# A change to a kernel

A Trainium2 kernel in raw Bass. Each change is traced through the code before it is run; then its result is given, and at the end why.

## The inputs

From the reference program:

~~~python
kernel_name = 'mk_adj_resnorm_d4_adj_r2_2a14a9'
~~~

The reference program's inputs, by name, type and shape:

~~~text
x: float32 [16, 512, 64]
adj: float32 [16, 512, 512]
nodemask: bool [16, 512]
L0_gnn_W1: float32 [64, 128]
L0_gnn_b1: float32 [128]
L0_gnn_W2: float32 [128, 64]
L0_gnn_b2: float32 [64]
L1_gnn_kernel: float32 [64, 64]
L2_gnn_gamma: float32 [64]
L2_gnn_beta: float32 [64]
L2_gnn_W: float32 [64, 64]
L2_gnn_b: float32 [64]
L3_gnn_W1: float32 [64, 64]
L3_gnn_b1: float32 [64]
L3_gnn_W2: float32 [64, 64]
L3_gnn_b2: float32 [64]
L3_gnn_W_ih: float32 [192, 64]
L3_gnn_b_ih: float32 [192]
L3_gnn_W_hh: float32 [192, 64]
L3_gnn_b_hh: float32 [192]
~~~

## The kernel

This version passes the check below. Parts that the changes do not touch are left out, as marked.

~~~python
from contextlib import ExitStack
import concourse.bass as bass
from concourse import mybir
ALU = mybir.AluOpType
ACT = mybir.ActivationFunctionType
DT = mybir.dt
F32, F16, BF16, U16, I16, I32, U8 = DT.float32, DT.float16, DT.bfloat16, DT.uint16, DT.int16, DT.int32, DT.uint8
B, N, C, H = 16, 512, 64, 128
P = 128
NT = N // P
PAIRS = B // 2
G = 16
# ... lines 13 to 15 left out
K = 6
# ... lines 17 to 21 left out
GROUPS = C // 8
STEEP = 64.0
MASKS = 2 * NT - 1
DEEP = 4
UNITS = K * GROUPS
PER_TILE = UNITS // NT
TURNS = K + K // 2
# ... lines 29 to 53 left out
def hold(eng, sem, value, passed):
    eng.wait_ge(sem, value)
    eng.sem_inc(passed, 1)
def half(g, h):
    return [(q, g * SLOTS + q, g) for q in range(h * SLOTS // 2, (h + 1) * SLOTS // 2)]
def build(nc, x_in, adj_in, mask_in, w0a, b0a, w0b, b0b, k1, gamma, beta, w2, b2,
          w3a, b3a, w3b, b3b, w_ih, b_ih, w_hh, b_hh, out):
    ctx = ExitStack()
    with ctx:
        def sb(name, shape, dt):
            return ctx.enter_context(nc.sbuf_tensor(name, shape, dt))
        def sem(name):
            return ctx.enter_context(nc.semaphore(name))
        parts_d = nc.dram_tensor("parts_d", [3, B, C, N], BF16, kind="Internal").ap()
        adjt_d = nc.dram_tensor("adjt_d", [B, P, NT, N], BF16, kind="Internal").ap()
# ... lines 69 to 79 stand in the diff
        k1_s = sb("k1_s", [C, C], F32)
        rank_t = sb("rank_t", [P, NT, B, C], F16)
# ... lines 82 to 90 left out
        with ExitStack() as bank_ctx:
            ring = [bank_ctx.enter_context(nc.psum_tensor(f"ring{i}", [P, 512], F32)) for i in range(2)]
# ... lines 93 to 100 stand in the diff
            def ss(name, shape, dt):
                return sort_ctx.enter_context(nc.sbuf_tensor(name, shape, dt))
# ... lines 103 to 120 left out
        def sb(name, shape, dt):
            return first_ctx.enter_context(nc.sbuf_tensor(name, shape, dt))
        eye = sb("eye", [P, NT, N], BF16)
        upper = sb("upper", [P, N], BF16)
        group_end = sb("group_end", [P, G, C], F16)
# ... lines 126 to 132 stand in the diff
        iota_m = sb("iota_m", [P, 2], I32)
# ... lines 134 to 143 stand in the diff
        adj_l = sb("adj_l", [P, NT, N], BF16)
        neigh_t = sb("neigh_t", [P, NT, N], BF16)
# ... lines 146 to 148 left out
        small_u = sb("small_u", [P, 4, NT], U16)
        mult3 = sb("mult3", [P, NT, 3], U16)
        low3 = sb("low3", [P, NT, 3], U16)
        frac3 = sb("frac3", [P, NT, 3], U16)
# ... lines 153 to 176 stand in the diff
        stats = sb("stats", [P, NT, 6], F32)
        moments = sb("moments", [P, NT, 2], F32)
        inv = sb("inv", [P, 2, NT], F32)
        first_ctx.close()
        sb = outer
# ... lines 182 to 204 left out
        last_dev = sb("last_dev", [P, B, NT], F32)
        names = """x_loaded w_loaded const cdone xT_ps xT_ev step_done stay_done swap_ready swap_used parts_ready
# ... lines 207 to 213 stand in the diff
            gate_ps rz_ready cand_ready new_ready graph_done last_var last_dev_ready tile_done""".split()
        S = {n: sem(n) for n in names}
        adjs_in = [sem(f"adjs_in{q}") for q in range(SLOTS)]
        block = ctx.enter_context(nc.Block())
        flat = "p a b -> p (a b)"
        def xb(b):
            return x_all[:, :, b, :]
        @block.sync
# ... lines 222 to 228 stand in the diff
                             (b3a_s[:, :], b3a.rearrange("(c o) -> c o", o=1)), (w3b_s[0:C, :], w3b),
                             (w3b_s[C:C + 1, :], b3b.rearrange("(o c) -> o c", o=1)),
# ... lines 231 to 234 left out
                sp.dma_start(dst, src).then_inc(S["w_loaded"], 16)
            for s in range(3):
                sp.wait_ge(S["parts_ready"], s + 1)
                for h in range(2):
                    sp.dma_start(parts_d[s].rearrange("(a h) c n -> h c a n", h=2)[h], parts[C * h:C * h + C, s]).then_inc(S["parts_out"], 16)
            def load_adj(b):
                sp.dma_start(adj_f[:, :, :], adj_in[b].rearrange("(t p) n -> p t n", p=P)).then_inc(S["adj_loaded"], 16)
            sp.wait_ge(S["parts_out"], 96)
            load_adj(0)
            def body(b, look):
                if look is not None:
# ... lines 246 to 248 left out
                    for q in range(4):
                        for s in range(3):
                            sp.dma_start(table[32 * q:32 * q + 32, s, :, 16 * q:16 * q + 16],
                                         parts_d[s, look].rearrange("(g q) (a e) -> q a g e", q=4, e=16)[q]).then_inc(S["table_in"], 16)
                    hold(sp, S["adj_out"], 16 * look + 16, S["sp_passed"])
                    sp.dma_start(adj_l[:, :, :], adjt_d[look]).then_inc(S["adjl_in"], 16)
                if b is not None:
# ... lines 256 to 262 stand in the diff
            body(1, 0)
            with sp.Fori(2, B - 1) as b:
# ... lines 265 to 267 left out
            sp.wait_ge(S["l1_done"], 1)
            with sp.Fori(0, B // SLOTS) as g0:
                b0 = g0 * SLOTS
                for q in range(SLOTS):
                    b = b0 + q
                    hold(sp, S["graph_done"], b + 1, S["sp_passed"])
                    sp.dma_start(adj_s[q][:, :, :], adjt_d[b]).then_inc(adjs_in[q], 16)
            for t in range(NT):
                sp.wait_ge(S["tile_done"], t + 1)
                sp.dma_start(out.rearrange("b (t p) c -> t p b c", p=P)[t], x_all[:, t]).then_inc(S["out_done"], 16)
            sp.wait_ge(S["out_done"], 64)
        @block.gpsimd
        def _(g):
            n = [0]
            def made(ins):
                ins.then_inc(S["const"], 1)
                n[0] += 1
            def here():
                g.wait_ge(S["const"], n[0])
            made(g.memset(ident[:, :], 0.0))
            made(g.iota(place[:, :], [[1, N]], base=0, channel_multiplier=0, allow_small_or_imprecise_dtypes=True))
            made(g.memset(ones_row[:, :], 1.0))
            here()
            made(g.affine_select(out=ident[:, :], in_=ident[:, :], compare_op=ALU.not_equal, fill=1.0, base=0,
# ... lines 292 to 297 stand in the diff
            g.drain().then_inc(S["cdone"], 1)
            g.wait_ge(S["parts_out"], 96)
# ... lines 300 to 308 stand in the diff
            made(g.memset(below[:, :, :, (G - 1) * C:], 1.0))
            made(g.memset(one_u[:, :], 1.0))
            made(g.iota(group_end[:, :, :], [[SPAN, G], [0, C]], base=SPAN, channel_multiplier=0, allow_small_or_imprecise_dtypes=True))
            made(g.iota(half_id[:, :, :, :], [[1, 2], [2, G], [0, C]], base=0, channel_multiplier=0, allow_small_or_imprecise_dtypes=True))
            made(g.iota(group_tag[:, :, :], [[1024, G], [0, C]], base=0, channel_multiplier=0, allow_small_or_imprecise_dtypes=True))
# ... lines 314 to 327 left out
            made(g.affine_select(out=sel_a2, in_=sel_a2, compare_op=ALU.is_ge, fill=0.0, base=31,
                                 pattern=[[-1, C * 32]], channel_multiplier=32))
            made(g.affine_select(out=sel_a[:, :], in_=sel_a[:, :], compare_op=ALU.is_ge, fill=0.0, base=31 - C * 32,
                                 pattern=[[-1, C * 32]], channel_multiplier=32))
            made(g.affine_select(out=sel_b[:, :], in_=sel_b[:, :], compare_op=ALU.is_ge, fill=0.0, base=15,
                                 pattern=[[-1, P * 16]], channel_multiplier=16))
            made(g.affine_select(out=sum16[:, :], in_=sum16[:, :], compare_op=ALU.is_ge, fill=0.0, base=15,
# ... lines 335 to 340 stand in the diff
            g.drain().then_inc(S["cdone"], 1)
        @block.tensor
        def _(pe):
            mm, tp = nc.tensor.matmul, nc.tensor.transpose
# ... lines 345 to 363 left out
            def turn_adj(b):
                for j in range(NT):
                    for i in range(NT):
                        if j == 0:
                            pe.wait_ge(S["adjb_ready"], NT * b + i + 1)
# ... lines 369 to 372 left out
            def graph(b, l):
                pe.wait_ge(S["neighT_ready"], b + 1)
                for i in range(NT):
                    for j in range(NT):
                        ins = mm(nb_sum[:, i:i + 1], neigh_t[:, j, P * i:P * i + P], ones_b[:, :], start=(j == 0), stop=(j == NT - 1))
# ... lines 378 to 383 stand in the diff
                        ins = mm(ring[i % 2][:, P * j:N], neigh_t[:, j, P * i:P * i + P], upper[:, 0:N - P * j], start=(j == 0), stop=(j == NT - 1))
                    ins.then_inc(S["cnt_ps"], 1)
                    if l is not None and i in (1, 2):
# ... lines 387 to 410 left out
            def spread(l, u):
                k, g8 = divmod(u, GROUPS)
                at, row = 32 * 8 * g8, (k % 2) * C + 8 * g8
                if u:
                    pe.wait_ge(S["near_ready"], UNITS * l + u)
                mm(bcast[:, 2, :], sel_b[:, 16 * row:16 * row + P], idx_bt[:, k // 2, :], start=True, stop=True).then_inc(S["place_ps"], 1)
                if u:
                    pe.wait_ge(S["hot_ready"], UNITS * l + u)
                mm(bcast[:, 0, :], sel_a[:, at:at + P], idx_t[:, k, :], start=True, stop=True)
                mm(bcast[:, 1, :], sel_a[:, at + P:at + 2 * P], idx_t[:, k, :], start=True, stop=True).then_inc(S["bc_ps"], 1)
            def lookup(l, u):
                k, g8 = divmod(u, GROUPS)
                if u == 0:
                    pe.wait_ge(S["table_in"], 192 * l + 192)
                pe.wait_ge(S["hot_ready"], UNITS * l + u + 1)
                if u >= 2:
                    pe.wait_ge(S["prod_ready"], UNITS * l + u - 1)
                for h in range(2):
                    for s in range(3):
# ... lines 430 to 449 stand in the diff
                    ins = mm(ring[0][:, C * i:C * i + C], ones_row[:, :], b0b_s[:, :], start=False, stop=True)
                ins.then_inc(S["y_ps"], 1)
                hold(pe, S["x1_ready"], l + 1, S["pe_passed"])
                for i in range(NT):
                    ins = tp(ring[1][0:C, P * i:P * i + P], pre[:, i, :], ident[:, :])
                ins.then_inc(S["fx_ps"], 1)
                pe.wait_ge(S["fx_ev"], 2 * l + 2)
# ... lines 457 to 461 left out
                for i in range(NT):
                    for j in range(NT):
                        for s in range(3):
                            ins = mm(ring[1][:, C * i:C * i + C], adj_l[:, j, P * i:P * i + P], split3[:, s, j, :],
                                     start=(j == 0 and s == 0), stop=(j == NT - 1 and s == 2))
                    ins.then_inc(S["g_ps"], 1)
            def body(b, l, more=True):
# ... lines 469 to 485 stand in the diff
                    lookup(l, 0)
# ... lines 487 to 495 stand in the diff
                        if b is not None and i + 1 < NT and q % 2 == 1:
                            chunk(b, i + 1, q // 2)
                        if l is not None:
# ... lines 499 to 508 stand in the diff
                        pe.wait_ge(S["cw_ev"], NT * CW * b + NT * CW)
                    dense(l)
                if b is not None:
                    if more:
                        turn_adj(b + 1)
                    pe.wait_ge(S["idx_ready"], b + 1)
                    if more:
                        pe.wait_ge(S["adjT_ev"], NT * b + 2 * NT)
                    for u in range(TURNS):
# ... lines 518 to 525 stand in the diff
            body(0, None)
            with pe.Fori(1, B - 1) as b:
                body(b, b - 1)
            body(B - 1, B - 2, more=False)
# ... lines 530 to 542 left out
            mm(bank[2][C:C + 1, 0, 0:C], bn_s[:, 3:4], w2_s[:, :], start=True, stop=True).then_inc(S["b2f_ps"], 1)
# ... lines 544 to 548 left out
            def stage(new, old):
# ... lines 550 to 552 left out
                for q, b, g in old:
                    hold(pe, S["ht_ev"], b + 1, S["pe_passed"])
                    mm(bank[q][0:C, 0, :], w3a_s[:, :], cur_t[q][0:C, :], start=True, stop=True).then_inc(S["m1_ps"], 1)
# ... lines 556 to 583 left out
                for q, b, g in old:
                    pe.wait_ge(S["msg_ev"], b + 1)
                    for i in range(NT):
                        dst = bank[q][:, i // 2, 256 * (i % 2):256 * (i % 2) + 256]
# ... lines 588 to 598 left out
        def _(act):
            run = nc.scalar.activation
            for t in range(1, NT, 2):
                act.dma_start(x_all[:, t], x_in.rearrange("b (t p) c -> t p b c", p=P)[t]).then_inc(S["x_loaded"], 16)
# ... lines 603 to 609 stand in the diff
            stays = 0
            for n, (p, r, d, m, at) in enumerate(steps):
                if r:
                    act.wait_ge(S["step_done"], n)
                    wait(act, S["stay_done"], stays)
                    for src, dst in zip(staying(keys[n % 2], p, d), staying(keys[1 - n % 2], p, d)):
# ... lines 616 to 619 left out
            for e, (p, r, d, m, at) in enumerate(reversed(steps)):
                if e >= 2:
                    act.wait_ge(S["swap_used"], e - 1)
                run(swap[:, e % 2, 0:PAIRS * m * p], swapped[:, at:at + PAIRS * m * p], ACT.Copy).then_inc(S["swap_ready"], 1)
            for a in range(PAIRS):
                act.wait_ge(S["rankT_ps"], a + 1)
                run(rank_t[:, :, 2 * a:2 * a + 2, :].rearrange("p t b c -> p t (b c)"),
                    ring[a % 2][:, :].rearrange("p (t q) -> p t q", t=NT), ACT.Copy).then_inc(S["rankT_ev"], 1)
            def convert(b):
# ... lines 629 to 633 left out
                for i in range(NT):
                    run(adj_b[:, i, :], adj_f[:, i, :], ACT.Copy, accum_out=rowsum[:, b, i:i + 1]).then_inc(S["adjb_ready"], 1)
                if not (isinstance(b, int) and b == 0):
                    act.wait_ge(S["adj_out"], 16 * b)
                for j in range(NT):
                    act.wait_ge(S["adjT_ps"], NT * b + j + 1)
                    run(adj_t[:, j, :], bcast[:, j % 2, :].bitcast(BF16)[:, 0:N], ACT.Copy).then_inc(S["adjT_ev"], 1)
            def chunk(b, i, n):
# ... lines 642 to 648 left out
                dst = cnt2[:, i % 2, 512 * n:512 * n + 512] if n < 2 else words[:, n // 2, 512 * (n % 2):512 * (n % 2) + 512]
                run(dst, ring[u % 2][:, :], ACT.Copy).then_inc(S["cw_ev"], 1)
            def mask(b, i, h, k):
                if k == 0:
                    act.wait_ge(S["limit_ready"], b + 1)
                    act.wait_ge(S["cw_ev"], NT * CW * b + CW * i + 2)
                    wait(act, S["mask_used"], 2 * (NT * b + i - 1) + h + 1)
# ... lines 656 to 660 left out
            def spread(l, u):
                act.wait_ge(S["place_ps"], UNITS * l + u + 1)
                if u >= DEEP:
                    act.wait_ge(S["prod_ready"], UNITS * l + u - DEEP + 1)
                run(near[:, u % DEEP], bcast[:, 2, :], ACT.Copy).then_inc(S["near_ready"], 1)
                act.wait_ge(S["bc_ps"], UNITS * l + u + 1)
# ... lines 667 to 673 stand in the diff
                run(inv[:, 0, :], small[:, 14, :], ACT.Sqrt).then_inc(S["sd_ready"], 1)
                act.wait_ge(S["z_ready"], 3 * l + 2)
                run(inv[:, 1, :], small[:, 13, :], ACT.Sqrt).then_inc(S["sd_ready"], 1)
                act.wait_ge(S["fx_ps"], 2 * l + 2)
                run(feat_t[:, :], ring[1][0:C, :], ACT.Copy).then_inc(S["fx_ev"], 1)
                act.wait_ge(S["z_ready"], 3 * l + 3)
# ... lines 680 to 685 stand in the diff
                    for n in range(CW):
                        chunk(b, 0, n)
                        if n == 1 and l is not None:
                            spread(l, 2)
                elif l is not None:
# ... lines 691 to 705 left out
                if l is not None:
                    dense(l)
                if b is not None:
                    if more:
# ... lines 710 to 716 stand in the diff
                body(b, b - 1)
            body(B - 1, B - 2, more=False)
            body(None, B - 1)
            act.wait_ge(S["wT_ps"], 1)
            run(wih_s[0:C, :], bank[0][0:C, 0, 0:3 * C], ACT.Copy).then_inc(S["w23_ready"], 1)
            run(whh_s[0:C, :], bank[0][0:C, 0, 3 * C:6 * C], ACT.Copy).then_inc(S["w23_ready"], 1)
            run(root[:, :, :], rowsum[:, :, :], ACT.Sqrt).then_inc(S["roots2"], 1)
            act.wait_ge(S["bn_var"], 1)
            run(bn_s[:, 1:2], bn_s[:, 0:1], ACT.Sqrt).then_inc(S["bn_dev"], 1)
            def stage(new, old):
                for q, b, g in old:
                    act.wait_ge(S["ht_ps"], b + 1)
                    run(cur_t[q][0:C, :], bank[q][0:C, 1, :], ACT.Copy).then_inc(S["ht_ev"], 1)
                for q, b, g in old:
                    act.wait_ge(S["m1_ps"], b + 1)
                    run(mid_t[q][0:C, :], bank[q][0:C, 0, :], ACT.Relu, bias=b3a_s[:, :]).then_inc(S["m1_ev"], 1)
                for q, b, g in new:
                    act.wait_ge(S["xt_ps"], b + 1)
                    run(cur_t[q][0:C, :], bank[q][0:C, 0, :], ACT.Copy).then_inc(S["xt_ev"], 1)
                for q, b, g in old:
                    act.wait_ge(S["msg_ps"], b + 1)
                    run(msg_t[q][0:C, :], bank[q][0:C, 0, :], ACT.Relu).then_inc(S["msg_ev"], 1)
                for q, b, g in new:
                    act.wait_ge(S["var_ready"], b + 1)
                    run(dev[q][:, 1, :], dev[q][:, 0, :], ACT.Sqrt).then_inc(S["dev_ready"], 1)
                for q, b, g in old:
                    act.wait_ge(S["gate_ps"], b + 1)
                    run(gate[q][:, :, :], bank[q][:, :, :].rearrange("p k (i n) -> p (k i) n", i=2)[:, :, 0:2 * C], ACT.Sigmoid).then_inc(S["rz_ready"], 1)
                for q, b, g in old:
                    act.wait_ge(S["cand_ready"], b + 1)
                    run(cand[q][:, :, :], scl[q][:, :, :], ACT.Tanh).then_inc(S["new_ready"], 1)
# ... lines 748 to 754 left out
            run(last_dev[:, :, :], last_mom[:, 1], ACT.Sqrt).then_inc(S["last_dev_ready"], 1)
        @block.vector
        def _(dve):
            v = nc.vector
            tt, ts, stt = v.tensor_tensor, v.tensor_scalar, v.scalar_tensor_tensor
            count = [0]
            def did(ins):
                ins.then_inc(S["dve_chain"], 1)
                count[0] += 1
                return count[0]
# ... lines 765 to 767 left out
            def then(ins):
                need(did(ins))
            def restart():
                need(count[0])
                dve.sem_clear(S["dve_chain"])
                count[0] = 0
            def tell(name):
                need(count[0])
                v.engine_nop().then_inc(S[name], 1)
# ... lines 777 to 800 left out
            for e, (p, r, d, m, at) in enumerate(reversed(steps)):
# ... lines 802 to 806 left out
                tt(de, de, sw, ALU.mult).then_inc(S["swap_used"], 1)
# ... lines 808 to 812 left out
            tell("rank_ready")
# ... lines 814 to 816 left out
            did(v.tensor_copy(iota_a[:, :], iota_m[:, 0:1]))
# ... lines 818 to 824 stand in the diff
            def rank_bits(b):
# ... lines 826 to 831 left out
            def members(b, j):
# ... lines 833 to 841 left out
                tt(halves, halves, rank_u[:, 1, j].unsqueeze(1).to_broadcast([P, 2 * G, C]), ALU.mult).then_inc(S["member_ready"], 1)
            nb, en, f1, f2, s1, s2 = (small[:, n, :] for n in range(6))
            def graph(b):
                members(b, 0)
                dve.wait_ge(S["adjb_ready"], NT * b + NT)
# ... lines 847 to 849 left out
                tell("neighT_ready")
                members(b, 1)
                members(b, 2)
# ... lines 853 to 858 stand in the diff
                then(ts(f2, small_u[:, 1, :], 2.0, 1.0, ALU.mult, ALU.add))
                did(tt(f1, f1, en, ALU.mult))
                then(tt(f2, f2, en, ALU.mult))
                did(ts(s1, f1, -1.0, None, ALU.add))
                then(ts(s2, f2, -1.0, None, ALU.add))
                for i in range(NT):
# ... lines 865 to 869 left out
                    tt(drop1[:, i, :], drop1[:, i, :], drop2[:, :], ALU.add).then_inc(S["drop_ready"], 1)
                members(b, 3)
                for j in range(NT):
                    dve.wait_ge(S["rs_ps"], NT * b + j + 1)
                    then(stt(out=kept_t[:, j, :], in0=ring[j % 2][:, :], scalar=0.0, in1=neigh_t[:, j, :], op0=ALU.is_equal, op1=ALU.mult))
                    tt(kept_t[:, j, P * j:P * j + P], kept_t[:, j, P * j:P * j + P], eye[:, j, P * j:P * j + P], ALU.add).then_inc(S["kept_ready"], 1)
                dve.wait_ge(S["nv_ps"], b + 1)
                for t in range(3):
                    did(ts(mult3[:, :, t], nv_sum, float(t + 1), -float(t + 1), ALU.mult, ALU.add))
# ... lines 879 to 885 stand in the diff
                for t in range(3):
                    did(ts(weight[:, :, t, 1], frac3[:, :, t], QW[t] / 4, None, ALU.mult))
                need(count[0])
                for t in range(3):
                    did(ts(weight[:, :, t, 0], weight[:, :, t, 1], -1.0, QW[t], ALU.mult, ALU.add))
# ... lines 891 to 916 stand in the diff
                    for q in range(PER_TILE):
                        unit(l, u + q)
                    return
                cnt = cnt2[:, i % 2]
# ... lines 921 to 930 left out
                for h in range(2):
# ... lines 932 to 935 left out
                    if h == 0:
                        dve.wait_ge(S["cw_ev"], NT * CW * b + CW * i + CW)
                        did(tt(change[:, :, 0:last], words[:, :, 0:last], words[:, :, C:], ALU.bitwise_xor))
                        v.tensor_copy(change[:, :, last:], words[:, :, 0:C]).then_inc(S["tile_read"], 1)
# ... lines 940 to 943 left out
                    for w in range(3):
# ... lines 945 to 947 left out
                        else:
                            ins.then_inc(S["mask_used"], 1)
                        if w + 1 >= early:
                            unit(l, at + w + 1)
                    dve.wait_ge(S["mask_used"], 2 * (NT * b + i) + h + 1)
                    a = picked[:, :, :, :].rearrange("p w k n -> p (w k) n")
                    n = G * C // 2
                    while n > C:
                        then(tt(a[:, :, 0:n], a[:, :, 0:n], a[:, :, n:2 * n], ALU.bitwise_xor))
                        if n >= G * C // 4:
                            unit(l, at + (4 if n == G * C // 2 else 5))
                        n //= 2
                    did(tt(result[:, :, i, 3 * h:3 * h + 3, :], picked[:, :, :, 0:C], picked[:, :, :, C:2 * C], ALU.bitwise_xor))
            big = NT * K * C
# ... lines 962 to 969 stand in the diff
                did(ts(t, x2, 2, 0x3333, ALU.logical_shift_right, ALU.bitwise_and))
                then(ts(x4, x2, 0x3333, None, ALU.bitwise_and))
                then(tt(x4, x4, t, ALU.add))
                then(ts(t, x4, 4, None, ALU.logical_shift_right))
                then(tt(t, t, x4, ALU.add))
                then(ts(x8, t, 0x0F0F, None, ALU.bitwise_and))
            cx, wl, wh = r3(0), r3(1), r3(2)
            x2, x4, x8, t, r, bit, sh, blk, t2 = tmp
# ... lines 978 to 982 left out
            def bits_first():
# ... lines 984 to 993 left out
                then(ts(t.bitcast(I16), bit, -1.0, None, ALU.mult))
                q3 = "p (q c) -> p q c"
                x16 = idx[:, :, :, 0, :].rearrange("p t k c -> p (t k) c")
# ... lines 997 to 1003 stand in the diff
                did(tt(t, t, bit, ALU.mult))
                then(ts(sh, bit, 3, None, ALU.logical_shift_left))
# ... lines 1006 to 1019 left out
            def norm_a():
# ... lines 1021 to 1026 left out
                then(ts(small[:, 14, :], moments[:, :, 1], EPS, None, ALU.add))
                tell("z_ready")
            def norm_b():
                then(v.reciprocal(inv[:, 0, :], inv[:, 0, :]))
# ... lines 1031 to 1041 stand in the diff
                    did(stt(out=pre[:, i, :], in0=ring[0][:, C * i:C * i + C], scalar=mask_t[:, i, bass.ds(l, 1)], in1=x_all[:, i, l, :], op0=ALU.mult, op1=ALU.add))
                need(count[0])
# ... lines 1044 to 1077 left out
            def body(b, l):
                if b is not None:
                    graph(b)
                for i in range(NT):
                    select(b, i, l)
# ... lines 1083 to 1090 stand in the diff
                    ffn_end(l)
                if b is not None:
                    pop(wl, x2, x4, x8, t)
                if l is not None:
# ... lines 1095 to 1099 left out
                if b is not None:
                    bits_third()
                    tell("idx_ready")
                if l is not None:
                    gcn_end(l)
                restart()
# ... lines 1106 to 1113 stand in the diff
                    did(v.memset(t[q][C:C + 1, :], 1.0))
            tell("l1_done")
# ... lines 1116 to 1153 left out
            def stage(new, old, done):
# ... lines 1155 to 1169 left out
                for q, b, g in new:
# ... lines 1171 to 1177 left out
                    ts(dev[q][:, 0, :], mom[q][:, :, 1], EPS, None, ALU.add).then_inc(S["var_ready"], 1)
                for q, b, g in new:
                    then(tt(cur[q][:, :, :], cur[q][:, :, :], spread_of(mom[q][:, :, 0]), ALU.subtract))
                for q, b, g in new:
                    dve.wait_ge(S["dev_ready"], b + 1)
                    then(v.reciprocal(dev[q][:, 1, :], dev[q][:, 1, :]))
                    tt(cur[q][:, :, :], cur[q][:, :, :], spread_of(dev[q][:, 1, :]), ALU.mult).then_inc(S["x3_ready"], 1)
                for q, b, g in old:
# ... lines 1186 to 1189 left out
                    tt(scl[q][:, :, :], pieces[:, :, 2 * C:3 * C], scl[q][:, :, :], ALU.add).then_inc(S["cand_ready"], 1)
# ... lines 1191 to 1237 left out
~~~

## The check

Each version is built for the chip and then run in the instruction-level simulator with its race detector on. The run must end, and the outputs must be finite and agree with the reference within bounds. A version can fail by a data race, a semaphore race, a deadlock, NaN or inf, wrong values, a read of memory that it has not written, or a refusal by the build. The simulator fills memory that was never written with NaN and refuses most reads of bytes that still belong to an earlier tile.

## Change 1, to the kernel above

~~~diff
--- before.py
+++ after.py
@@ -69,11 +69,12 @@
         x_all = sb("x_all", [P, NT, B, C], F32)
         ident = sb("ident", [P, P], F32)
         identb = sb("identb", [P, P], BF16)
+        identh = sb("identh", [P, P], F16)
         rowsum = sb("rowsum", [P, B, NT], F32)
         mask_t = sb("mask_t", [P, NT, B], F32)
         stage_w = sb("stage_w", [P, 5, C], F32)
         ones_row = sb("ones_row", [1, P], F32)
-        w0a_s = sb("w0a_s", [C, H], F32)
+        w0a_s = sb("w0a_s", [2 * C, H], F32)
         b0a_s = sb("b0a_s", [H, 1], F32)
         w0b_s = sb("w0b_s", [H, C], F32)
         b0b_s = sb("b0b_s", [1, C], F32)
@@ -93,8 +94,7 @@
             bcast = bank_ctx.enter_context(nc.psum_tensor("bcast", [P, 3, 512], F32))
             rows = [bank_ctx.enter_context(nc.psum_tensor(f"rows{i}", [P, 512], F32)) for i in range(2)]
             found_bank = bank_ctx.enter_context(nc.psum_tensor("found_bank", [P, 512], F32))
-        found = found_bank[:, 0:NT * C].rearrange("p (t c) -> p t c", t=NT)
-        nb_sum, nv_sum = (found_bank[:, NT * C + NT * n:NT * C + NT * n + NT] for n in range(2))
+        nb_sum = nv_sum = ring[1][:, 0:NT]
         bank = [ctx.enter_context(nc.psum_tensor(f"bank{i}", [P, 2, 512], F32)) for i in range(SLOTS)]
         sort_ctx = ExitStack()
         with sort_ctx:
@@ -126,7 +126,7 @@
         half_id = sb("half_id", [P, 2, G, C], F16)
         group_tag = sb("group_tag", [P, G, C], U16)
         one_u = sb("one_u", [P, C], U16)
-        sel_a = sb("sel_a", [P, C * 32], BF16)
+        sel_a = sb("sel_a", [P, C * 32], F16)
         eq_bias = sb("eq_bias", [P, 1], F32)
         sel_b = sb("sel_b", [P, P * 16], BF16)
         iota_p = sb("iota_p", [P, 1], I32)
@@ -134,10 +134,13 @@
         iota_a = sb("iota_a", [P, 1], F32)
         iota_b = sb("iota_b", [P, 1], F32)
         sum16 = sb("sum16", [P, 8], F32)
+        sum_to = sb("sum_to", [P, GROUPS, C], F32)
         ones_b = sb("ones_b", [P, 1], BF16)
         below = sb("below", [P, 2, 3, G * C], BF16)
         table = sb("table", [P, 3, 2 * GROUPS, C], BF16)
-        adj_f = sb("adj_f", [P, NT, N], F32)
+        late = sb("late", [P, 4, G * C], U16)
+        change = late[:, 0:3, :]
+        adj_f = late[:, :, :].rearrange("p a n -> p (a n)").bitcast(F32).rearrange("p (t n) -> p t n", t=NT)
         adj_b = sb("adj_b", [P, NT, N], BF16)
         neigh = sb("neigh", [P, NT, N], BF16)
         adj_t = sb("adj_t", [P, NT, N], BF16)
@@ -153,24 +156,23 @@
         limit = sb("limit", [P, NT, 3, 2], F32)
         edge = sb("edge", [P, NT, 3, 2], F32)
         weight = sb("weight", [P, NT, 3, 2], F32)
-        weight_old = sb("weight_old", [P, NT, 3, 2], F32)
         member = sb("member", [P, NT, 3, G * C], BF16)
         rank_u = sb("rank_u", [P, 2, NT, C], U16)
         half_of = sb("half_of", [P, NT, C], F16)
         cnt2 = sb("cnt2", [P, 2, G * C], F16)
         words = sb("words", [P, 3, G * C], U16)
-        change = sb("change", [P, 3, G * C], U16)
         picked = sb("picked", [P, 3, 3, G * C], U16)
         result = sb("result", [P, 3, NT, K, C], U16)
-        idx = sb("idx", [P, NT, K, 2, C], BF16)
+        idx = sb("idx", [P, NT, K, 2, C], F16)
         idx_b = sb("idx_b", [P, NT, K * C], BF16)
-        idx_t = sb("idx_t", [P, K, N], BF16)
+        idx_t = sb("idx_t", [P, K, N], F16)
         idx_bt = sb("idx_bt", [P, 3, N], BF16)
         near = sb("near", [P, DEEP, N], BF16)
         hot = sb("hot", [P, DEEP, 2, N], BF16)
-        prod = sb("prod", [P, 3, N], F32)
+        prod = sb("prod", [P, DEEP, N], F32)
+        x_now = sb("x_now", [P, NT, C], F32)
         agg = sb("agg", [P, NT, C], F32)
-        hid_t, feat_t = prod[:, 0, :], prod[0:C, 1, :]
+        hid_t, sum_t, feat_t = prod[:, 0, :], prod[:, 1, :], prod[0:C, 1, :]
         pre = sb("pre", [P, NT, C], F32)
         scaled = sb("scaled", [P, NT, C], F32)
         split3 = near[:, 0:2, :].rearrange("p a n -> p (a n)")[:, 0:3 * NT * C].rearrange("p (s t c) -> p s t c", s=3, t=NT)
@@ -207,7 +209,7 @@
             parts_out rank_ready rankT_ps rankT_ev mask_ready mT_ps adj_loaded adjb_ready adjT_ps adjT_ev adj_out
             neighT_ready nb_ps cnt_ps drop_ready rs_ps kept_ready nv_ps nv_read member_ready cw_ps cw_ev
             tile_read limit_ready mask_made mask_used idx_ready idxT_ps idxT_ev table_in adjl_in bc_ps place_ps
-            near_ready hot_ready row_ps prod_ready found_ps acc_done ffn_x fx_ps fx_ev h_ps h_ev y_ps z_ready
+            near_ready hot_ready row_ps prod_ready found_ps x_copied nb_read fx_ps fx_ev h_ps h_ev y_ps z_ready
             sd_ready x1_ready tr_ps split_ready g_ps dve_chain out_done sp_passed pe_passed w23_ready wT_ps
             l1_done bT_ps bn_read bn_var bn_dev bn_shift b2f_ps w2f_ready roots2 cur_ready xt_ps xt_ev lin_ps
             cut_ready agg_ps var_ready dev_ready x3_ready ht_ps ht_ev m1_ps m1_ev m2_ps cut2_ready msg_ps msg_ev
@@ -222,7 +224,7 @@
         def _(sp):
             for t in range(0, NT, 2):
                 sp.dma_start(x_all[:, t], x_in.rearrange("b (t p) c -> t p b c", p=P)[t]).then_inc(S["x_loaded"], 16)
-            for dst, src in ((w0a_s[:, :], w0a), (b0a_s[:, :], b0a.rearrange("(h o) -> h o", o=1)), (w0b_s[:, :], w0b),
+            for dst, src in ((w0a_s[0:C, :], w0a), (w0a_s[C:2 * C, :], w0a), (b0a_s[:, :], b0a.rearrange("(h o) -> h o", o=1)), (w0b_s[:, :], w0b),
                              (b0b_s[:, :], b0b.rearrange("(o c) -> o c", o=1)), (k1_s[:, :], k1), (mask_u[:, :], mask_in),
                              (gamma_s[:, :], gamma.rearrange("(c o) -> c o", o=1)), (beta_s[:, :], beta.rearrange("(c o) -> c o", o=1)),
                              (w2_s[:, :], w2), (b2_s[C:C + 1, :], b2.rearrange("(o c) -> o c", o=1)), (w3a_s[:, :], w3a),
@@ -256,7 +258,7 @@
                     hold(sp, S["adjT_ev"], NT * b + NT, S["sp_passed"])
                     sp.dma_start(adjt_d[b], adj_t[:, :, :]).then_inc(S["adj_out"], 16)
                     if not (isinstance(b, int) and b == B - 1):
-                        hold(sp, S["adjb_ready"], NT * b + NT, S["sp_passed"])
+                        hold(sp, S["mask_used"], 2 * NT * b + 2 * NT, S["sp_passed"])
                         load_adj(b + 1)
             body(0, None)
             sp.wait_ge(S["cdone"], 2)
@@ -292,6 +294,7 @@
                                  pattern=[[-1, P]], channel_multiplier=1))
             here()
             made(g.tensor_copy(identb[:, :], ident[:, :]))
+            made(g.tensor_copy(identh[:, :], ident[:, :]))
             for a in range(PAIRS):
                 made(g.tensor_copy(perm[:, a, :], place[:, :]))
             here()
@@ -300,9 +303,10 @@
             made(g.memset(eye[:, :, :], 0.0))
             made(g.iota(iota_p[:, :], [[1, 1]], base=0, channel_multiplier=1))
             made(g.memset(upper[:, :], 1.0))
-            sel_a2 = table[:, 0:2, :, :].rearrange("p s g c -> p (s g c)")
-            made(g.iota(sel_a2, [[0, C], [2, 32]], base=-32, channel_multiplier=0, allow_small_or_imprecise_dtypes=True))
-            made(g.memset(sel_a[:, :], -1.0))
+            sel_a2 = table[:, 0:2, :, :].bitcast(F16).rearrange("p s g c -> p (s g c)")
+            made(g.iota(sel_a2, [[0, C], [1, 32]], base=-16, channel_multiplier=0, allow_small_or_imprecise_dtypes=True))
+            made(g.memset(sel_a[:, :], 1.0))
+            made(g.memset(sum_to[:, :, :], 0.0))
             made(g.memset(sel_b[:, :], 1.0))
             made(g.memset(sum16[:, :], 1.0))
             made(g.memset(ones_b[:, :], 1.0))
@@ -335,6 +339,8 @@
                                  pattern=[[16, 8]], channel_multiplier=-1))
             here()
             made(g.tensor_tensor(sel_a[:, :], sel_a[:, :], sel_a2, ALU.add))
+            for g8 in range(GROUPS):
+                made(g.tensor_copy(sum_to[:, g8, 8 * g8:8 * g8 + 8], sum16[:, :]))
             here()
             made(g.memset(table[:, :, :, :], 0.0))
             here()
@@ -378,6 +384,8 @@
                 ins.then_inc(S["nb_ps"], 1)
                 for i in range(NT):
                     pe.wait_ge(S["adjT_ev"], NT * b + NT)
+                    if i == 1:
+                        pe.wait_ge(S["nb_read"], b + 1)
                     if i >= 2:
                         pe.wait_ge(S["drop_ready"], NT * b + i - 1)
                     for j in range(NT):
@@ -430,20 +438,17 @@
                         ins = mm(rows[u % 2][C * h:C * h + C, :], table[:, s, 2 * g8 + h, :], hot[:, u % DEEP, h, :], start=(s == 0), stop=(s == 2))
                 ins.then_inc(S["row_ps"], 1)
             def total(l, u):
-                k, g8 = divmod(u, GROUPS)
-                if g8 == 0 and k >= 1:
-                    pe.wait_ge(S["acc_done"], K * l + k)
+                g8, h = u % GROUPS, u % 2
                 pe.wait_ge(S["prod_ready"], UNITS * l + u + 1)
-                for i in range(NT):
-                    ins = mm(found[:, i, 8 * g8:8 * g8 + 8], prod[:, u % 3, P * i:P * i + P], sum16[:, :], start=True, stop=True)
-                ins.then_inc(S["found_ps"], 1)
+                mm(found_bank[C * h:C * h + C, :], sum_to[:, g8, :], prod[:, u % DEEP, :], start=(u < 2), stop=(u == UNITS - 1),
+                   skip_group_check=True).then_inc(S["found_ps"], 1)
             def dense(l):
-                hold(pe, S["ffn_x"], l + 1, S["pe_passed"])
-                for i in range(NT):
-                    ins = tp(ring[0][0:C, P * i:P * i + P], scaled[:, i, :], ident[:, :])
+                hold(pe, S["x_copied"], l + 1, S["pe_passed"])
+                for i in range(NT):
+                    ins = mm(found_bank[0:C, P * i:P * i + P], x_now[:, i, :], ident[:, :], start=False, stop=(i == NT - 1), skip_group_check=True)
                 ins.then_inc(S["fx_ps"], 1)
                 pe.wait_ge(S["fx_ev"], 2 * l + 1)
-                mm(ring[1][:, :], w0a_s[:, :], feat_t[:, :], start=True, stop=True).then_inc(S["h_ps"], 1)
+                mm(ring[1][:, :], w0a_s[:, :], sum_t[:, :], start=True, stop=True).then_inc(S["h_ps"], 1)
                 pe.wait_ge(S["h_ev"], l + 1)
                 for i in range(NT):
                     mm(ring[0][:, C * i:C * i + C], hid_t[:, P * i:P * i + P], w0b_s[:, :], start=True, stop=False)
@@ -469,17 +474,19 @@
                 if b is not None:
                     graph(b, l)
                     for n in range(CW):
+                        if n == 1:
+                            pe.wait_ge(S["nv_read"], b + 1)
                         chunk(b, 0, n)
                         if n == 1:
-                            pe.wait_ge(S["nv_read"], b + 1)
                             if l is not None:
                                 spread(l, 2)
                         if n == 3 and l is not None:
                             lookup(l, 2)
-                            total(l, 0)
                     if l is not None:
                         spread(l, 3)
                         lookup(l, 3)
+                        total(l, 0)
+                        total(l, 1)
                 elif l is not None:
                     spread(l, 0)
                     spread(l, 1)
@@ -487,9 +494,10 @@
                     lookup(l, 1)
                     spread(l, 2)
                     lookup(l, 2)
-                    total(l, 0)
                     spread(l, 3)
                     lookup(l, 3)
+                    total(l, 0)
+                    total(l, 1)
                 for i in range(NT):
                     for q in range(PER_TILE):
                         u = PER_TILE * i + q
@@ -499,10 +507,11 @@
                             if u > 1 and u + 2 < UNITS:
                                 spread(l, u + 2)
                             if u >= 4:
-                                total(l, u - 3)
                                 lookup(l, u)
+                                if u % 2:
+                                    total(l, u - 3)
+                                    total(l, u - 2)
                 if l is not None:
-                    total(l, UNITS - 3)
                     total(l, UNITS - 2)
                     total(l, UNITS - 1)
                     if b is not None:
@@ -518,8 +527,10 @@
                         if u >= 2:
                             pe.wait_ge(S["idxT_ev"], TURNS * b + u - 1)
                         for i in range(NT):
-                            src = idx[:, i, u, :, :].rearrange(flat) if u < K else idx_b[:, i, P * (u - K):P * (u - K) + P]
-                            ins = tp(bcast[:, u % 2, :].bitcast(BF16)[:, P * i:P * i + P], src, identb[:, :])
+                            if u < K:
+                                ins = tp(bcast[:, u % 2, :].bitcast(F16)[:, P * i:P * i + P], idx[:, i, u, :, :].rearrange(flat), identh[:, :])
+                            else:
+                                ins = tp(bcast[:, u % 2, :].bitcast(BF16)[:, P * i:P * i + P], idx_b[:, i, P * (u - K):P * (u - K) + P], identb[:, :])
                         ins.then_inc(S["idxT_ps"], 1)
                     pe.wait_ge(S["idxT_ev"], TURNS * b + TURNS)
             turn_adj(0)
@@ -603,7 +614,7 @@
             for a in range(PAIRS):
                 act.wait_ge(S["xT_ps"], a + 1)
                 run(keys[0][:, a, :], ring[a % 2][:, :], ACT.Copy).then_inc(S["xT_ev"], 1)
-            act.wait_ge(S["w_loaded"], 16 * 18)
+            act.wait_ge(S["w_loaded"], 16 * 19)
             run(mask_f[:, :], mask_u[:, :], ACT.Copy).then_inc(S["mask_ready"], 1)
             act.wait_ge(S["mT_ps"], 1)
             run(mask_t[:, :, :].rearrange(flat), bcast[:, 0, 0:NT * B], ACT.Copy).then_inc(S["mask_ready"], 1)
@@ -667,7 +678,7 @@
                 run(hot[:, u % DEEP].rearrange(flat), bcast[:, 0:2, :].rearrange(flat), ACT.Relu, bias=eq_bias[:, :]).then_inc(S["hot_ready"], 1)
             def dense(l):
                 act.wait_ge(S["fx_ps"], 2 * l + 1)
-                run(feat_t[:, :], ring[0][0:C, :], ACT.Copy).then_inc(S["fx_ev"], 1)
+                run(sum_t[:, :], found_bank[:, :], ACT.Copy).then_inc(S["fx_ev"], 1)
                 act.wait_ge(S["h_ps"], l + 1)
                 run(hid_t[:, :], ring[1][:, :], ACT.Relu, bias=b0a_s[:, :]).then_inc(S["h_ev"], 1)
                 act.wait_ge(S["z_ready"], 3 * l + 1)
@@ -680,6 +691,7 @@
                 run(inv[:, 0, :], small[:, 14, :], ACT.Sqrt).then_inc(S["sd_ready"], 1)
             def body(b, l, more=True):
                 if l is not None:
+                    run(x_now[:, :, :], xb(l), ACT.Copy).then_inc(S["x_copied"], 1)
                     spread(l, 0)
                     spread(l, 1)
                 if b is not None:
@@ -710,7 +722,7 @@
                         convert(b + 1)
                     for u in range(TURNS):
                         act.wait_ge(S["idxT_ps"], TURNS * b + u + 1)
-                        run(idx_t[:, u, :] if u < K else idx_bt[:, u - K, :], bcast[:, u % 2, :].bitcast(BF16)[:, 0:N], ACT.Copy).then_inc(S["idxT_ev"], 1)
+                        run(idx_t[:, u, :] if u < K else idx_bt[:, u - K, :], bcast[:, u % 2, :].bitcast(F16 if u < K else BF16)[:, 0:N], ACT.Copy).then_inc(S["idxT_ev"], 1)
             convert(0)
             body(0, None)
             with act.Fori(1, B - 1) as b:
@@ -818,7 +830,7 @@
             then(v.tensor_copy(iota_b[:, :], iota_m[:, 1:2]))
             then(ts(iota_a[:, :], iota_a[:, :], -16.0, None, ALU.add))
             then(tt(iota_a[:, :], iota_a[:, :], iota_a[:, :], ALU.mult))
-            then(ts(eq_bias[:, :], iota_a[:, :], -1.0, 1.0, ALU.mult, ALU.add))
+            then(ts(eq_bias[:, :], iota_a[:, :], -0.5, None, ALU.mult))
             dve.wait_ge(S["mask_ready"], 2)
             dve.wait_ge(S["rankT_ev"], PAIRS)
             restart()
@@ -853,6 +865,7 @@
                 dve.wait_ge(S["nb_ps"], b + 1)
                 did(ts(en, nb_sum, float(TRIM), None, ALU.is_gt))
                 then(ts(small_u[:, 0, :], nb_sum, 1.0, None, ALU.add))
+                tell("nb_read")
                 did(tt(en, en, mask_t[:, :, b], ALU.mult))
                 then(ts(small_u[:, 1, :], small_u[:, 0, :], 1, None, ALU.logical_shift_right))
                 did(ts(f1, small_u[:, 1, :], 1.0, None, ALU.add))
@@ -879,7 +892,6 @@
                 tell("nv_read")
                 did(ts(low3[:, :, :], mult3[:, :, :], 2, None, ALU.logical_shift_right))
                 then(ts(frac3[:, :, :], mult3[:, :, :], 3, None, ALU.bitwise_and))
-                did(v.tensor_copy(weight_old[:, :, :, :], weight[:, :, :, :]) if not (isinstance(b, int) and b == 0) else v.memset(weight_old[:, :, :, :], 0.0))
                 did(ts(limit[:, :, :, 0], low3[:, :, :], 0.0, None, ALU.add))
                 then(ts(limit[:, :, :, 1], low3[:, :, :], 1.0, None, ALU.add))
                 ts(edge[:, :, :, :], limit[:, :, :, :], 0.5, STEEP, ALU.add, ALU.mult).then_inc(S["limit_ready"], 1)
@@ -891,26 +903,13 @@
                 need(count[0])
             def value(l, u):
                 dve.wait_ge(S["row_ps"], UNITS * l + u + 1)
-                if u >= 3:
-                    dve.wait_ge(S["found_ps"], UNITS * l + u - 2)
-                stt(out=prod[:, u % 3, :], in0=near[:, u % DEEP, :], scalar=iota_b[:, :], in1=rows[u % 2][:, :], op0=ALU.is_equal, op1=ALU.mult).then_inc(S["prod_ready"], 1)
-            def add_up(l, k):
-                dve.wait_ge(S["found_ps"], UNITS * l + GROUPS * (k + 1))
-                if k:
-                    dve.wait_ge(S["acc_done"], K * l + k)
-                for i in range(NT):
-                    w = weight_old[:, i, k // 2, k % 2:k % 2 + 1]
-                    if k == 0:
-                        ins = ts(agg[:, i, :], found[:, i, :], w, None, ALU.mult)
-                    else:
-                        ins = stt(out=agg[:, i, :], in0=found[:, i, :], scalar=w, in1=agg[:, i, :], op0=ALU.mult, op1=ALU.add)
-                ins.then_inc(S["acc_done"], 1)
+                if u >= DEEP:
+                    dve.wait_ge(S["found_ps"], UNITS * l + u - DEEP + 1)
+                stt(out=prod[:, u % DEEP, :], in0=near[:, u % DEEP, :], scalar=iota_b[:, :], in1=rows[u % 2][:, :], op0=ALU.is_equal, op1=ALU.mult).then_inc(S["prod_ready"], 1)
             def unit(l, u):
                 if l is None:
                     return
                 value(l, u)
-                if u % GROUPS == 1 and u > GROUPS:
-                    add_up(l, u // GROUPS - 1)
             def select(b, i, l):
                 u = PER_TILE * i
                 if b is None:
@@ -962,8 +961,8 @@
             def r3(n):
                 return result[:, n].rearrange("p t k c -> p (t k c)")
             pool9 = picked[:, :, :, :].rearrange("p w k n -> p (w k n)")
-            more = change[:, :, :].rearrange(flat)
-            tmp = [pool9[:, big * n:big * n + big] for n in range(6)] + [more[:, big * n:big * n + big] for n in range(2)] + [words[:, 0:2, :].rearrange(flat)[:, 0:big]]
+            more = words[:, :, :].rearrange(flat)
+            tmp = [pool9[:, big * n:big * n + big] for n in range(6)] + [cnt2[:, :, :].bitcast(U16).rearrange(flat)[:, 0:big]] + [more[:, big * n:big * n + big] for n in range(2)]
             def pop(word, x2, x4, x8, t):
                 then(ts(t, word, 1, 0x5555, ALU.logical_shift_right, ALU.bitwise_and))
                 then(tt(x2, word, t, ALU.subtract))
@@ -997,7 +996,10 @@
                 did(stt(out=x16, in0=blk.rearrange(q3, c=C), scalar=-16.0, in1=bit.rearrange(q3, c=C), op0=ALU.add, op1=ALU.add))
                 then(tt(t, t, wh, ALU.bitwise_and))
                 then(tt(wl, wl, t, ALU.bitwise_xor))
-                did(tt(idx[:, :, :, 1, :].rearrange("p t k c -> p (t k) c"), x16, x16, ALU.mult))
+                squared = t2.bitcast(F16).rearrange(q3, c=C)
+                then(tt(squared, x16, x16, ALU.mult))
+                did(stt(out=idx[:, :, :, 1, :].rearrange("p t k c -> p (t k) c"), in0=squared, scalar=-0.5,
+                        in1=weight[:, :, :, :].rearrange("p i t s -> p (i t s)").unsqueeze(2).to_broadcast([P, NT * K, C]), op0=ALU.mult, op1=ALU.add))
             def bits_second():
                 then(ts(t, x8, 255, None, ALU.bitwise_and))
                 then(tt(bit, r, t, ALU.is_ge))
@@ -1031,11 +1033,6 @@
                 for i in range(NT):
                     did(ts(pre[:, i, :], pre[:, i, :], moments[:, i, 0:1], inv[:, 0, i:i + 1], ALU.subtract, ALU.mult))
                 need(count[0])
-            def ffn_start(l):
-                add_up(l, K - 1)
-                dve.wait_ge(S["acc_done"], K * l + K)
-                then(tt(scaled[:, :, :], xb(l), agg[:, :, :], ALU.add))
-                tell("ffn_x")
             def ffn_end(l):
                 dve.wait_ge(S["y_ps"], l + 1)
                 for i in range(NT):
@@ -1083,8 +1080,6 @@
                 need(count[0]) if count[0] else None
                 if b is not None:
                     bits_start()
-                if l is not None:
-                    ffn_start(l)
                 if b is not None:
                     bits_first()
                 if l is not None:
@@ -1106,8 +1101,6 @@
             body(0, None)
             with dve.Fori(1, B) as b:
                 body(b, b - 1)
-            dve.wait_ge(S["idxT_ev"], TURNS * B)
-            then(v.tensor_copy(weight_old[:, :, :, :], weight[:, :, :, :]))
             body(None, B - 1)
             for q in range(SLOTS):
                 for t in (cur_t, mid_t, msg_t):
~~~

### Trace

1. Hunks in order.
   - Adds `identh`; `w0a_s` grows to 128 rows.
   - Removes `found`; puts `nb_sum`/`nv_sum` in `ring[1][:, 0:4]`.
   - `sel_a`, `idx`, `idx_t` become F16.
   - Adds `sum_to`. `late` holds both `change` and `adj_f`.
   - Drops `weight_old`; `prod` goes to 4 slots; adds `x_now` and `sum_t`.
   - Semaphores: `x_copied`, `nb_read` replace `acc_done`, `ffn_x`.
   - SP: a second `w0a` load; `load_adj(b+1)` now waits on `mask_used`.
   - Pool: new constants.
   - PE: `nb_read` wait, `total` accumulating in `found_bank`, `dense` adding x there, moved `nv_read`, paired totals, F16 transposes.
   - ACT: 19 loads, `sum_t`, `x_now`, F16 view.
   - DVE: `eq_bias`, `nb_read`, no `add_up` or `ffn_start`, moved temporaries, weight folded into `idx`.

2. Does `late` fit both users? `late` is 4·1024·2 = 8192 B per partition. `adj_f` is 4·512·4 = 8192 B. `change` takes the first 6144 B. In b, DVE writes `change` only in `select`, after `graph(b)` waited for `adjb_ready` NT*b+NT, so `adj_f` has been read. The next load is held by `mask_used` at 8b+8. The last printed demand in a tile is `2*(NT*b+i)+h+1`; with i=3, h=1 it is 8b+8, so the numbers agree. The old late reader of `change`, `more`, now sits in `words`. No read of `change` is printed after the last mask step.

3. Can the later load stall the machine? SP `body(b, b-1)` issues the table and `adj_l` loads first and holds on `mask_used` afterwards. Units of l=b-1 need only those. ACT reaches `convert(b+1)` after `dense(l)`, and DVE selection does not need it. For b=0 there are no units. No cycle closes.

4. Temporaries: big = 4·6·64 = 1536. `picked` gives 9216 = 6·1536, `cnt2` 2048 ≥ 1536, `words` 3072 = 2·1536. ACT rewrites `cnt2` and `words` for b+1 only after its `idxT_ps` waits of b, which follow `idx_ready` and so all bit work. `squared` uses `t2`; whether `t2` holds a live value there lies in left-out lines.

5. `nb_sum` in bank ring[1]. The matmuls start after `neighT_ready` b+1, so DVE reads of ring[1] from the previous body are done. `cnt` i=0 goes to ring[0]; i=1 now waits `nb_read` b+1. On DVE both `nb_sum` reads precede `tell("nb_read")`, which waits for the chain. That bank is protected. DVE needs only `nb_ps` to reach it, so no cycle forms.

6. `nv_sum` in the same bank: chunk n=0 uses ring[0], and before n=1 PE waits `nv_read`, told after the three `mult3` reads. Does the nv matmul begin before DVE has read rs j=3 from ring[1]? It needs all four `kept_t` parts, but its exact waits are left out. A wait only for part j would leave a gap; this cannot be settled here.

7. Accumulation in `found_bank`. u=0 starts partitions 0..63, u=1 starts 64..127. The Trainium skill (PSUM page) states that `first_mm` clears the bank over only the quadrants written, so the second start leaves the first half alone. u=2..47 add. Then x adds onto partitions 0..63 in four column blocks. `sum_to[:, g8, 8g8:8g8+8]` sends each group of 16 partitions to its own channel and zeros elsewhere. Even groups land in the lower half, odd in the upper. `w0a_s` with both copies sums the halves over K=128, giving w0a.T(x+agg). For the next l, start comes after ACT's copy, since PE waited `fx_ev` 2l+1.

8. Totals and slots. Prologue: total 0, 1. Loop: u=5 gives 2, 3; u=7 gives 4, 5; u=47 gives 44, 45; then 46, 47. That is 48. `value` u=4 needs `found_ps` 1, u=6 needs 3. Total 2 comes after lookup(5), which needs `prod_ready` 4 (units 0..3). Unit 6 also needs lookup(6), which needs prod 5. Progress holds. The last `value` u=47 needs found 44; total 43 is issued at u=45. That closes too.

9. `sum_t` and `feat_t` share prod slot 1. `sum_t` is written after every total has read `prod`. `feat_t` is written after y, hence after the h matmul read `sum_t`. New-l units 2 and 3 carry no wait; DVE has already waited `y_ps`, which follows totals 46 and 47 on PE.

10. `x_now`: ACT copies x_all of l. The DMA order reaches ACT through `xT_ps`. PE waits `x_copied` l+1, one increment per l. The overwrite for l+1 follows ACT's `fx_ps` wait. DVE's final write of x_all[l] comes after `g_ps`, later than the copy.

11. Removed waits: `ffn_x` also ordered ring[0]/ring[1] against DVE. With b present PE waits `cw_ev`; with b None the `prod_ready` of l already follows `gcn_end(l-1)`. `weight` is now read in `bits_first` of the same b and rewritten by the next `graph` on the same engine with chain waits. The count after the last `restart()` is 0, and `need(count[0]) if count[0] else None` covers the empty case.

12. Arithmetic. Row 2 carries w − x²/2, row 1 x·m, bias −m²/2, so relu(w − (x−m)²/2). A match gives w; a neighbour gives w − 0.5, zero if w ≤ 0.5. With x=−16 the value is −128+w, where F16 steps are 1/16. Weights are multiples of QW/4, so QW of 1/4 and 1/2 are exact; QW itself is left out. The bf16 `hot` holds such weights exactly. `weight` has 4·6 = 24 entries in (i, t, s) order, matching (t k).

13. Types and constants. The F16 transposes use `identh` into an F16 view, and `sel_a` and `idx_t` are both F16. `sel_a2` is 2·16·64 = 2048 elements = C·32. `sum16` is finished before the `here()` ahead of the copies. `w_loaded` 19 matches one more DMA; other waits on it are not printed. SBUF shrinks overall: −6144 against about 5.4 KiB added.

14. Weighing: no printed line shows a fault. Open points are the nv wait, QW, and `t2`. The riskiest new access is the `cnt` i=1 write over `nb_sum`, closed by `pe.wait_ge(S["nb_read"], b + 1)`. The version should pass; if not, a race in ring[1] or values from weight rounding would come first.

Verdict before the run: it passes the check (chance of passing: 77 in 100).

### Result

The version passed the check. It also gave the right result on a Trainium2 chip.

## Why change 1 passed

A near version failed with a data race:

~~~text
RaceCondition: Single-core race (core 0)
WRITE(late) without proper synchronization with prior op READ(late) which is Activation instruction #192, but this WRITE is only synchronized with Activation instructions through #190.
Prior Instruction I-5191 : ACT Activation out=[dt.bfloat16@adj_b_set+512:[[2048, 128], [1, 512]], dt.float32@rowsum_set+5:[[64, 128], [1, 1]]] in=[dt.float32@late_set+512:[[2048, 128], [1, 512]], 0, 1, 0] func=ActivationFunctionType.Copy  update:S[adjb_ready]++1
[cut]
~~~

From that version to this one:

~~~diff
--- before.py
+++ after.py
@@ -962,6 +962,6 @@
                 return result[:, n].rearrange("p t k c -> p (t k c)")
             pool9 = picked[:, :, :, :].rearrange("p w k n -> p (w k n)")
-            more = change[:, :, :].rearrange(flat)
-            tmp = [pool9[:, big * n:big * n + big] for n in range(6)] + [more[:, big * n:big * n + big] for n in range(2)] + [words[:, 0:2, :].rearrange(flat)[:, 0:big]]
+            more = words[:, :, :].rearrange(flat)
+            tmp = [pool9[:, big * n:big * n + big] for n in range(6)] + [cnt2[:, :, :].bitcast(U16).rearrange(flat)[:, 0:big]] + [more[:, big * n:big * n + big] for n in range(2)]
             def pop(word, x2, x4, x8, t):
                 then(ts(t, word, 1, 0x5555, ALU.logical_shift_right, ALU.bitwise_and))
~~~

The tightest place is `late`, which now backs both `change` and `adj_f`. SP waits for `mask_used` at `2 * NT * b + 2 * NT`, then `load_adj(b + 1)` fills it and ACT `convert(b + 1)` reads it. DVE meanwhile continues with `pop` and the bit steps, whose scratch is `tmp`. This version puts that scratch in `picked`, `cnt2` and `words`, so after its last mask step DVE has no printed write to `late` until the next `select`. That comes after `graph` waits `adjb_ready` at `NT * b + NT`.

The near version built `sh` and `blk` from `more = change[:, :, :]`, inside `late`. Its message names ACT reading `late_set+512` into `adj_b_set+512` with `rowsum_set+5`: graph 1, tile 1. The cut message does not name the unordered writer, but the only lines that differ take `sh` and `blk` out of `late`, so it is a DVE write of one of them, in the body of graph 0. Nothing printed makes those writes wait for the conversion, and a wait there was not what the fix added: it moved the bytes.

The deciding rule comes from the code and the message: a buffer released to the next load may not serve as scratch afterwards until the reader of that load has been waited for. In the passing kernel before the change, `change` and `adj_f` were separate tensors.

The trace in hindsight. The forecast was right. Steps 2 and 4 decided it: `mask_used` 8b+8 guards the load, and the temporaries sit in `words` and `cnt2`. Step 2 calls `more` a "late reader"; it is also written, as `sh` and `blk` in the near version, and this write is the race that the repair removed. Step 14 ranked `nb_sum` as riskiest, while the near run points to `late`. Step 13, "about 5.4 KiB added": 256+2048+2048+1024 = 5376 B, or 5.25 KiB, against 6144+96 removed. Step 9 names units 2 and 3 only; units 0 to 3 all lack the `found_ps` wait, and slot 1 rests on left-out lines. Steps 4, 6 and 12 left `t2`, the nv wait and `QW` open; the simulator pass and the right chip result show no failure from them in those runs.

To carry over. When two buffers are merged and the wait for the next load is moved to the last main use of one, list every later alias of that buffer, scratch slices included, and check that none is read or written between the release and the end of the new reader.
